# A change to a kernel

A Trainium2 kernel in raw Bass. Each change is traced through the code before it is run; then its result is given, and at the end why.

## The inputs

From the reference program:

~~~python
kernel_name = 'mk_seq_preln_d2_jaxref_r8_991cf0'
~~~

The reference program's inputs, by name, type and shape:

~~~text
L0_attn_x: float32 [1, 2048, 128]
L0_attn_in_proj_w: float32 [128, 512]
L0_attn_conv_w: float32 [256, 1, 4]
L0_attn_conv_b: float32 [256]
L0_attn_x_proj_w: float32 [256, 33]
L0_attn_dt_w: float32 [1, 256]
L0_attn_dt_b: float32 [256]
L0_attn_A_log: float32 [256, 16]
L0_attn_D_param: float32 [256]
L0_attn_out_proj_w: float32 [256, 128]
L0_ffn_shared_w1: float32 [512, 128]
L0_ffn_shared_w2: float32 [128, 512]
L0_ffn_experts_w1: float32 [8, 512, 128]
L0_ffn_experts_w2: float32 [8, 128, 512]
L0_ffn_gate_w: float32 [8, 128]
L1_attn_Wq_w: float32 [128, 128]
L1_attn_Wq_b: float32 [128]
L1_attn_Wk_w: float32 [128, 128]
L1_attn_Wk_b: float32 [128]
L1_attn_Wv_w: float32 [128, 128]
L1_attn_Wv_b: float32 [128]
L1_attn_convq_w: float32 [128, 128, 3]
L1_attn_convq_b: float32 [128]
L1_attn_convk_w: float32 [128, 128, 3]
L1_attn_convk_b: float32 [128]
L1_attn_qproj_w: float32 [128, 256]
L1_attn_qproj_b: float32 [128]
L1_attn_kproj_w: float32 [128, 256]
L1_attn_kproj_b: float32 [128]
L1_attn_tau1_w: float32 [256, 1, 3]
L1_attn_tau1_b: float32 [256]
L1_attn_tau2_w: float32 [16, 256, 1]
L1_attn_tau2_b: float32 [16]
L1_attn_del1_w: float32 [256, 1, 3]
L1_attn_del1_b: float32 [256]
L1_attn_del2_w: float32 [16, 256, 1]
L1_attn_del2_b: float32 [16]
L1_attn_out_w: float32 [128, 128]
L1_attn_out_b: float32 [128]
L1_ffn_W1: float32 [8, 128, 512]
L1_ffn_b1: float32 [8, 512]
L1_ffn_W2: float32 [8, 512, 128]
L1_ffn_b2: float32 [8, 128]
~~~

## The kernel

This version passes the check below. Parts that the changes do not touch are left out, as marked.

~~~python
from contextlib import ExitStack
import concourse.bass as bass
import numpy as np
from concourse import mybir
ALU = mybir.AluOpType
ACT = mybir.ActivationFunctionType
AX = mybir.AxisListType
F32 = mybir.dt.float32
BF16 = mybir.dt.bfloat16
T = 2048
NB = T // 128
NH = 16
NG = 16
C = 512
NS = 64
E20 = float(np.float32(np.exp(20.0)))
# ... lines 17 to 23 left out
    def wait_ge(self, sem, value):
        if value > self.past.get(sem.name, 0):
            self.past[sem.name] = value
            self.e.wait_ge(sem, value)
# ... lines 28 to 37 left out
def pull(gen, n=1):
    for _ in range(n):
        if gen is not None and next(gen, 0) == 0:
            return None
    return gen
# ... lines 43 to 45 left out
def idle(n):
    for _ in range(n):
        yield
def scan_order(p):
    first = p["prolog"](0)
    pull(first, 2)
    p["tables"]()
    drain(first)
    pgen = sgen = None
    for k in range(-2, NS + 1):
        if k >= 0 and k % 16 == 0 and k // 16 < 3:
            pgen = p["prolog"](k // 16 + 1)
        if k % 16 == 2 and k > 16:
            drain(sgen)
# ... lines 60 to 83 stand in the diff
            p["clamp"](k + 2)
        pull(pgen)
        pull(sgen)
        if k >= 17 and k % 16 == 1:
            p["collect"](k // 16 - 1)
        if 0 <= k - 1 < NS:
            p["sums"](k - 1)
# ... lines 91 to 93 left out
    drain(sgen)
    p["collect"](3)
    lgen = chain(p["later"](), p["combine"]())
    for _ in chain(p["epilog"](3), both(p["gates"](3), p["ffn"](3))):
        pull(lgen)
    drain(lgen)
def both(a, b):
    while next(a, 0) is None:
        yield
        next(b)
        yield
# ... lines 105 to 111 stand in the diff
            collect=nothing, sums=nothing)
HALVES = 32
LEAD_MAXIMA = 10
# ... lines 115 to 121 left out
ATT_IDLE = {name: lambda *_: None for name in (
    "first", "maxima", "finish", "score", "pv", "evac", "turn", "heads", "project", "normed", "flip", "gates", "bias",
# ... lines 124 to 195 left out
def build(nc, A, out):
    with ExitStack() as ctx:
        S = Signals(nc, ctx)
# ... lines 199 to 201 left out
        def bank(i):
            return PS[:, i, :]
        x_tok = sb("x_tok", [128, NB, 128])
        xnT = sb("xnT", [128, T + 2])
        XN = xnT[:, 1:T + 1]
        ident = sb("ident", [128, 128])
        cst = sb("cst", [128, 5])
# ... lines 209 to 217 left out
        t2w = sb("t2w", [128, 2, 128])
        d2w = sb("d2w", [128, 2, 16])
        bb = sb("bb", [128, 2, 128])
# ... lines 221 to 230 stand in the diff
            w_al = sa("w_al", [128, 2, 16])
            w_D = sa("w_D", [128, 2])
            w_out = sa("w_out", [128, 2, 128])
            Am = sa("Am", [128, 32])
            f_w1 = sa("f_w1", [128, 9, 512])
            f_w2 = sa("f_w2", [128, 9, 4, 128])
# ... lines 237 to 257 stand in the diff
            Cb = [sa(f"Cb{i}", [128, C])[:, :] for i in range(3)]
            TH = [sa(f"TH{i}", [128, C])[:, :] for i in range(3)]
            HB1 = [sa(f"HB{i}", [128, C])[:, :] for i in range(8)]
# ... lines 261 to 268 left out
            def sa(name, shape, dt=F32):
                return sb(name, shape, dt, ph)
# ... lines 271 to 313 left out
        def flat(v):
            return v.rearrange("p g c -> p (g c)")
# ... lines 316 to 319 left out
        X_IN, W_SCAN, W_FFN, W_ATT, W_BIAS = 16, 16 * 9, 16 * 12, 16 * 14, 16 * 2
# ... lines 321 to 330 left out
        def tensor_program(e):
# ... lines 332 to 336 left out
            def prolog(tc):
                ts = slice(512 * tc, 512 * tc + 512)
                Ux = U[tc % 3]
# ... lines 340 to 362 stand in the diff
                yield
                for g in range(2):
                    w.wait_ge(S("p_u"), 2 * tc + g + 1)
# ... lines 366 to 387 stand in the diff
                    w.wait_ge(S("xC"), k + 1)
                    if n == 0:
                        w.wait_ge(S("y"), 2 * (tc - 1) + g + 1)
                    e.matmul(bank(g), ident[:, :], wb[k % 3][:, g, :], start=(n == 0), stop=(n == 15)).then_inc(
                        S("mm_sum"), 1)
            def epilog(tc):
                Ux = U[tc % 3]
                yield
                w.wait_ge(S("yz"), 2 * tc + 2)
# ... lines 397 to 427 left out
            def ffn(tc):
                ts = slice(512 * tc, 512 * tc + 512)
                for x in range(9):
                    for j in range(4):
                        i = 36 * tc + 4 * x + j
                        w.wait_ge(S("hid"), i - 1)
                        e.matmul(bank(4 + i % 2), f_w1[:, x, 128 * j:128 * j + 128], XN[:, ts], start=True,
# ... lines 435 to 440 left out
                    yield
            def later():
                for tc in range(3):
# ... lines 444 to 450 stand in the diff
                for i, (cn, pn) in enumerate((("convq", "qproj"), ("convk", "kproj"))):
                    w.wait_ge(S("p_ln"), 7)
                    w.wait_ge(S("c_bias"), i)
# ... lines 454 to 457 left out
                    t.then_inc(S("mm_comb"), 1)
                    yield from idle(3)
                    w.wait_ge(S("c_evac"), i + 1)
# ... lines 461 to 467 stand in the diff
            transposes(0, xn3, S("p_tp"))
            evac = 0
            for i, wn in ((1, "Wk"), (0, "Wq")):
                for q in range(4):
# ... lines 472 to 474 left out
                    e.matmul(bank(2 + evac % 4), W[wn][:, :], XN[:, 512 * q:512 * q + 512], start=True,
# ... lines 476 to 599 left out
            def gates(q, m):
# ... lines 601 to 606 left out
            def bias(q, m):
                to = take_max(m)
                w.wait_ge(*freed(slot["gates"]))
# ... lines 610 to 632 left out
            attention_order(ATT_IDLE | dict(first=first, maxima=maxima, finish=finish, score=score, pv=pv, turn=turn,
                                            heads=heads, project=project, flip=flip, gates=gates, bias=bias, up=up,
                                            down=down))
        def scalar_program(e):
            w = Waits(e)
            w.wait_ge(S("d_scan"), W_SCAN)
            e.activation(Am[:, :], w_al[:, :, :].rearrange("p g n -> p (g n)"), ACT.Exp).then_inc(S("Am"), 1)
# ... lines 640 to 661 stand in the diff
                    w.wait_ge(S("yz"), 2 * (tc - 1))
                    e.activation(Zx[:, g, :], bank(7), ACT.Tanh, scale=0.5).then_inc(S("p_thz"), 1)
                    yield
# ... lines 665 to 677 stand in the diff
                    w.wait_ge(S("p_mm_dt"), i + 1)
                    w.wait_ge(S("p_dl"), i)
                    e.activation(vv[:, :], bank(7), ACT.Identity, bias=w_db[:, g:g + 1]).then_inc(S("p_vv"), 1)
                    w.wait_ge(S("p_u"), 2 * tc + 2)
                    e.activation(yy, bank(7), ACT.Abs, bias=w_db[:, g:g + 1]).then_inc(S("p_spa"), 1)
                    w.wait_ge(S("p_spa"), i + 1)
                    e.activation(yy, yy, ACT.Exp, scale=-1.0).then_inc(S("p_spe"), 1)
                    yield
                    for r in range(5):
                        w.wait_ge(S("const"), 7)
# ... lines 688 to 701 stand in the diff
                    w.wait_ge(S("p_dl"), 2 * tc + g + 1)
# ... lines 703 to 720 stand in the diff
                yield from idle(5)
                w.wait_ge(S("gt"), 18 * tc + 12)
                e.activation(mx[:, 2, :], mx[:, 2, :], ACT.Exp).then_inc(S("g_exp"), 1)
                yield from idle(4)
            def ffn(tc):
                for i in range(36 * tc, 36 * tc + 36):
                    w.wait_ge(S("mm_up"), i + 1)
                    w.wait_ge(S("hid"), i - 2)
                    e.activation(TH[i % 3], bank(4 + i % 2), ACT.Tanh, scale=0.5).then_inc(S("th"), 1)
                    yield
                yield from idle(5)
            def later():
                for tc in range(3):
                    yield from idle(4)
                    w.wait_ge(S("p_tp"), 4 + tc + 1)
                    e.activation(XN[:, 512 * tc:512 * tc + 512], bank(7), ACT.Copy).then_inc(S("p_ln"), 1)
                    yield
            def combine():
                for i, cn in enumerate(("convq", "convk")):
                    yield
                    w.wait_ge(S("mm_comb"), i + 1)
# ... lines 742 to 749 stand in the diff
            def template(slot):
                w.wait_ge(S("tmpl"), 7)
                e.activation(QP[:, slot, :, :], tmpl[:, :].unsqueeze(2).to_broadcast([128, 8, 512]),
                             ACT.Copy).then_inc(S("q_tmpl"), 1)
            template(0)
            template(1)
            for evac in range(8):
# ... lines 757 to 759 left out
                e.activation(PD[i][:, 1 + 512 * q:513 + 512 * q], bank(2 + q), ACT.Identity,
                             bias=cols[:, i:i + 1]).then_inc(S("proj"), 1)
            def conv(i):
                for q in range(4):
                    w.wait_ge(S("mm_conv"), 4 * (1 - i) + q + 1)
                    e.activation(C3[i][:, 512 * q:512 * q + 512], bank(2 + q), ACT.Identity,
                                 bias=cols[:, 4 + i:5 + i]).then_inc(S("conv"), 1)
            def gate(i):
                out_, bcol, M = ((tauR, cols[:, 6:7], 128), (delT, cols[0:16, 7:8], 16))[i]
                for q in range(4):
                    w.wait_ge(S("mm_gates"), 4 * i + q + 1)
                    e.activation(out_[:, 512 * q:512 * q + 512], bank(2 + q)[0:M, :], ACT.Sigmoid,
                                 bias=bcol).then_inc(S("gate"), 1)
# ... lines 773 to 779 left out
            def finish(G, m):
# ... lines 781 to 785 left out
                e.activation(nm, max_banks(m)[0:4, 0, :], ACT.Copy).then_inc(freed(m)[0], 1)
# ... lines 787 to 796 left out
            def heads(q, m):
                w.wait_ge(S("m_full"), m + 1)
                e.activation(att, max_banks(m)[:, 0, :], ACT.Copy).then_inc(freed(m)[0], 1)
            def flip(q, m):
                w.wait_ge(S("m_full"), m + 1)
                e.activation(XN[:, 512 * q:512 * q + 512], max_banks(m)[:, 0, :], ACT.Copy).then_inc(freed(m)[0], 1)
            def gates(q, m):
                w.wait_ge(S("m_full"), m + 1)
                e.activation(gT[:, :], max_banks(m)[0:8, 0, :], ACT.Copy).then_inc(freed(m)[0], 1)
            def up(i, s):
# ... lines 807 to 813 left out
                e.activation(HB3[i % 8], bank(s % 3), ACT.Relu, bias=h_b1[:, x % 8, j:j + 1]).then_inc(
# ... lines 815 to 818 left out
            attention_order(ATT_IDLE | dict(finish=finish, score=score, heads=heads, flip=flip,
                                            gates=gates, up=up, down=down))
        def vector_program(e):
            w = Waits(e)
# ... lines 823 to 831 stand in the diff
                yield
                w.wait_ge(S(pre + "_st"), 8 * i + 4)
# ... lines 834 to 836 left out
                e.tensor_scalar(rstd[:, st:st + 4], mv[:, st:st + 4, 1], 1e-5, None, ALU.add).then_inc(
                    S(pre + "_rs"), 1)
                yield from idle(2)
# ... lines 840 to 842 left out
                for b in range(4):
                    e.tensor_scalar(xn[:, b, :], x_tok[:, 4 * tc + b, :], mv[:, st + b, 0:1],
# ... lines 845 to 876 stand in the diff
                    w.wait_ge(S("p_thz"), 2 * tc + g + 1)
                    e.scalar_tensor_tensor(out=Zx[:, g, :], in0=Zx[:, g, :], scalar=1.0, in1=bank(7), op0=ALU.add,
# ... lines 879 to 898 stand in the diff
                    w.wait_ge(S("p_spe"), i + 1)
                    w.wait_ge(S("p_u"), 2 * tc + 2)
                    w.wait_ge(S("p_dl"), i)
                    e.tensor_scalar(pp_, yy, LEAD, None, ALU.mult).then_inc(S("p_pp"), 1)
                    for r, (_, im) in enumerate(PAIRS):
# ... lines 904 to 910 stand in the diff
                    w.wait_ge(S("p_vv"), i + 1)
                    w.wait_ge(S("a"), 32 * (tc - 1))
                    e.scalar_tensor_tensor(out=Dx[:, g, :], in0=vv[:, :], scalar=0.0, in1=pp_, op0=ALU.max,
                                           op1=ALU.add).then_inc(S("p_dl"), 1)
                    yield
            def clamp(k):
# ... lines 917 to 940 stand in the diff
                Ux = U[tc % 3]
                for g in range(2):
                    w.wait_ge(S("mm_sum"), 2 * (16 * tc + 15) + g + 1)
                    w.wait_ge(S("p_du"), 2 * tc + g + 1)
                    e.scalar_tensor_tensor(out=Ux[:, g, :], in0=Ux[:, g, :], scalar=w_D[:, g:g + 1], in1=bank(g),
                                           op0=ALU.mult, op1=ALU.add).then_inc(S("y"), 1)
            def epilog(tc):
                Ux, Zx = U[tc % 3], ZS[tc % 2]
                for g in range(2):
                    w.wait_ge(S("y"), 2 * tc + g + 1)
                    w.wait_ge(S("p_z"), 2 * tc + 2)
                    e.scalar_tensor_tensor(out=Ux[:, g, :], in0=Ux[:, g, :], scalar=0.5, in1=Zx[:, g, :], op0=ALU.mult,
                                           op1=ALU.mult).then_inc(S("yz"), 1)
                yield from idle(4)
                xs = x_tok[:, 4 * tc:4 * tc + 4, :].rearrange("p b d -> p (b d)")
                w.wait_ge(S("mm_out"), tc + 1)
                e.tensor_tensor(xs, xs, bank(6), ALU.add).then_inc(S("x_res"), 1)
# ... lines 958 to 964 left out
            def gates(tc):
                n = 18 * tc
                def bc(v):
                    return v.unsqueeze(2).to_broadcast([128, 4, 8])
                def first_max(n, mv_, onehot):
                    e.tensor_reduce(mv_, lg[:, :, :], AX.X, ALU.max).then_inc(S("gt"), 1)
                    w.wait_ge(S("gt"), n + 1)
# ... lines 972 to 978 stand in the diff
                    yield
                    w.wait_ge(S("gt"), n + 4)
                    e.tensor_tensor(onehot, tmp[:, :, :], bc(mx[:, 2, :]), ALU.is_equal).then_inc(S("gt"), 1)
# ... lines 982 to 984 left out
                e.scalar_tensor_tensor(out=lg[:, :, :], in0=oh[:, :, :], scalar=-3.0e38, in1=lg[:, :, :], op0=ALU.mult,
                                       op1=ALU.add).then_inc(S("gt"), 1)
# ... lines 987 to 990 left out
                e.tensor_tensor(mx[:, 2, :], mx[:, 1, :], mx[:, 0, :], ALU.subtract).then_inc(S("gt"), 1)
                yield from idle(2)
                w.wait_ge(S("g_exp"), tc + 1)
                e.tensor_scalar(mx[:, 3, :], mx[:, 2, :], 2.0, 2.0, ALU.mult, ALU.add).then_inc(S("gt"), 1)
# ... lines 995 to 997 left out
                e.tensor_tensor(mx[:, 2, :], mx[:, 2, :], mx[:, 3, :], ALU.mult).then_inc(S("gt"), 1)
                yield
                e.tensor_tensor(oh[:, :, :], oh[:, :, :], bc(mx[:, 3, :]), ALU.mult).then_inc(S("gt"), 1)
                w.wait_ge(S("gt"), n + 15)
                e.tensor_tensor(G[:, :, :], G[:, :, :], bc(mx[:, 2, :]), ALU.mult).then_inc(S("gt"), 1)
                w.wait_ge(S("gt"), n + 17)
                e.tensor_tensor(G[:, :, :], G[:, :, :], oh[:, :, :], ALU.add).then_inc(S("gt"), 1)
                yield from idle(2)
            def hide(i):
                w.wait_ge(S("th"), i + 1)
                w.wait_ge(S("mm_down"), 4 * (i // 4 - 1))
                e.scalar_tensor_tensor(out=HB1[i % 8], in0=TH[i % 3], scalar=1.0, in1=bank(4 + i % 2), op0=ALU.add,
                                       op1=ALU.mult).then_inc(S("hid"), 1)
            def add_expert(tc, x):
                n = 4 * (9 * tc + x)
                for b in range(4):
# ... lines 1014 to 1018 left out
                    e.scalar_tensor_tensor(out=xs, in0=bank(6)[:, 128 * b:128 * b + 128],
                                           scalar=G[:, b, x - 1:x] if x else 0.5, in1=xs, op0=ALU.mult,
                                           op1=ALU.add).then_inc(S("x_ffn"), 1)
            def ffn(tc):
# ... lines 1023 to 1035 left out
            def later():
                for tc in range(3):
                    w.wait_ge(S("x_ffn"), 36 * (tc + 1))
                    w.wait_ge(S("p_pp"), 48)
                    yield from norm(4 + tc, tc, xn1, 4 * (tc % 2), "p")
            def combine():
                for i, (cn, pn) in enumerate((("convq", "qproj"), ("convk", "kproj"))):
                    yield from idle(2)
                    w.wait_ge(S("c_evac"), i + 1)
                    e.tensor_tensor(W[cn][:, 1, :], W[cn][:, 1, :], W[pn][:, 0, :], ALU.add).then_inc(S("c_w"), 1)
                    yield from idle(2)
                    w.wait_ge(S("mm_cbias"), i + 1)
                    e.tensor_tensor(cols[:, 4 + i:5 + i], cols[:, 4 + i:5 + i], bank(7)[:, 0:1], ALU.add).then_inc(
                        S("c_bias"), 1)
                    yield
            scan_order(IDLE | dict(prolog=prolog, clamp=clamp, scanP=scanP, mulW=mulW, scanX=scanX, collect=collect,
                                   epilog=epilog, gates=gates, ffn=ffn, later=later, combine=combine))
            meet(e, w, "dve")
            drain(norm(7, 3, xn3, 0, "p"))
            for i in range(2):
                for g in range(2):
# ... lines 1057 to 1060 left out
                    e.tensor_scalar(c, xnT[:, 0:T], t1w[:, i, g, 0:1], t1w[:, i, g, 3:4], ALU.mult, ALU.add).then_inc(
                        S("t1"), 1)
                    for j in (1, 2):
                        w.wait_ge(S("t1"), n + j)
                        e.scalar_tensor_tensor(out=c, in0=xnT[:, j:j + T], scalar=t1w[:, i, g, j:j + 1], in1=c,
                                               op0=ALU.mult, op1=ALU.add).then_inc(S("t1"), 1)
# ... lines 1067 to 1143 left out
            def project(q, m):
                xs = x_tok[:, 4 * q:4 * q + 4, :]
                w.wait_ge(S("m_full"), m + 1)
                e.tensor_tensor(xs, xs, max_banks(m)[:, 0, :].rearrange("p (b d) -> p b d", b=4), ALU.add).then_inc(
                    freed(m)[0], 1)
                w.wait_ge(*freed(m))
                e.tensor_tensor(xs, xs, bb[:, 1:2, :].to_broadcast([128, 4, 128]), ALU.add).then_inc(S("x_att"), 1)
# ... lines 1151 to 1155 left out
            def flip(q, m):
# ... lines 1157 to 1160 left out
                e.tensor_tensor(s_, xn4[:, :, 0], xn4[:, :, 1], ALU.add).then_inc(S("h_cnt"), 1)
                def count(dst, src, m, n):
# ... lines 1163 to 1166 left out
                    e.tensor_reduce(dst, c16[:, :, 0:m], AX.X, ALU.add).then_inc(S("h_cnt"), 1)
                count(a_, s_, 16, n + 1)
                w.wait_ge(S("h_cnt"), n + 3)
                e.tensor_scalar(s_, s_, -1.0, None, ALU.mult).then_inc(S("h_cnt"), 1)
                count(b_, s_, 16, n + 4)
                w.wait_ge(S("h_cnt"), n + 6)
                e.tensor_tensor(tr, a_, b_, ALU.subtract).then_inc(S("h_cnt"), 1)
                w.wait_ge(S("h_cnt"), n + 7)
                e.tensor_scalar(a_, tr, 16.0, 0.125, ALU.add, ALU.mult).then_inc(S("h_cnt"), 1)
                count(b_, a_, 4, n + 8)
                w.wait_ge(S("h_cnt"), n + 10)
                e.scalar_tensor_tensor(out=tr, in0=b_, scalar=-8.0, in1=tr, op0=ALU.mult, op1=ALU.add).then_inc(
                    S("h_cnt"), 1)
                w.wait_ge(S("h_cnt"), n + 11)
                e.tensor_scalar(tr, tr, 16.0, None, ALU.add).then_inc(S("h_cnt"), 1)
# ... lines 1182 to 1187 left out
                e.tensor_tensor(Gq, Gq, G2[:, :, :], ALU.add).then_inc(S("h_gate"), 1)
                w.wait_ge(S("h_gate"), 4 * q + 3)
                e.tensor_scalar(Gq, Gq, 0.5, None, ALU.mult).then_inc(S("h_gate"), 1)
            def bias(q, m):
                xs = x_tok[:, 4 * q:4 * q + 4, :].rearrange("p b d -> p (b d)")
                w.wait_ge(S("m_full"), m + 1)
                e.tensor_tensor(xs, xs, max_banks(m)[:, 0, :], ALU.add).then_inc(freed(m)[0], 1)
                slot["bias", q] = m
            def down(d, m):
# ... lines 1197 to 1201 left out
                w.wait_ge(*freed(slot["x", b] if x % 8 else slot["bias", q]))
                e.scalar_tensor_tensor(out=xs, in0=max_banks(m)[:, 0, 0:128],
                                       scalar=Gh[:, 4 * q + b, x % 8:x % 8 + 1], in1=xs, op0=ALU.mult,
                                       op1=ALU.add).then_inc(freed(m)[0], 1)
                slot["x", b] = m
            slot = {}
            attention_order(ATT_IDLE | dict(first=first, maxima=maxima, finish=finish, evac=evac, turn=turn,
                                            project=project, normed=normed, flip=flip, bias=bias, down=down))
        def gpsimd_program(e):
            w = Waits(e)
            e.memset(ident[:, :], 0.0).then_inc(S("const"), 1)
            w.wait_ge(S("const"), 1)
            e.affine_select(out=ident[:, :], in_=ident[:, :], compare_op=ALU.not_equal, fill=1.0, base=0,
                            pattern=[[-1, 128]], channel_multiplier=1).then_inc(S("const"), 1)
# ... lines 1216 to 1241 stand in the diff
                    w.wait_ge(S("p_u"), 2 * tc + g + 1)
                    w.wait_ge(S("wB"), 16 * (tc - 1))
                    e.tensor_tensor(DU[tc % 2][:, g, :], DL[tc % 2][:, g, :], U[tc % 3][:, g, :], ALU.mult).then_inc(
                        S("p_du"), 1)
# ... lines 1246 to 1252 stand in the diff
                                ALU.mult).then_inc(S("wB"), 1)
# ... lines 1254 to 1260 stand in the diff
                    e.tensor_copy(hl[:, :].rearrange("p (g n) -> p g n", g=2)[:, :, n:n + 1],
                                  pb[k % 2][:, :, C - 1:C]).then_inc(S("hl"), 1)
            def epilog(tc):
                yield from idle(6)
                power(tc, 8 + 4 * (tc % 2), "e")
                yield from idle(6)
            def later():
                for tc in range(3):
                    yield
                    power(4 + tc, 4 * (tc % 2), "p")
                    yield from idle(4)
            scan_order(IDLE | dict(tables=tables, prolog=prolog, mulB=mulB, mulC=mulC, epilog=epilog, later=later))
# ... lines 1273 to 1278 left out
            for n, p in enumerate((48, 49, 50, 112, 113, 114)):
                w.wait_ge(S("tmpl"), n + 1)
                e.affine_select(out=tmpl[:, :], in_=tmpl[:, :], compare_op=ALU.not_equal, fill=1.0, base=-p,
                                pattern=[[0, 1]], channel_multiplier=1).then_inc(S("tmpl"), 1)
            e.memset(KS[:, :, :].bitcast(mybir.dt.uint32), 0x3F803F80).then_inc(S("ones"), 1)
# ... lines 1284 to 1292 left out
            def finish(G, m):
# ... lines 1294 to 1299 left out
                e.tensor_tensor(n1, nm, n3[:, 0, :], ALU.subtract).then_inc(S("n3"), 1)
# ... lines 1301 to 1303 left out
                e.tensor_tensor(n2, n1, n3[:, 1, :], ALU.subtract).then_inc(S("n3"), 1)
                w.wait_ge(S("n3"), 5 * G + 4)
                e.tensor_copy(n3[:, 2, :], n2).then_inc(S("n3"), 1)
            attention_order(ATT_IDLE | dict(finish=finish, project=lambda q, m: power(q, 4 * q, "h")))
        def sync_program(e):
# ... lines 1309 to 1316 stand in the diff
            e.dma_start(w_dt[32:33, :], A["L0_attn_dt_w"]).then_inc(S("d_scan"), 16)
            e.dma_start(w_db[:, :], A["L0_attn_dt_b"]).then_inc(S("d_scan"), 16)
            e.dma_start(w_al[:, :, :], A["L0_attn_A_log"].rearrange("(g p) n -> p g n", p=128)).then_inc(
                S("d_scan"), 16)
            e.dma_start(w_D[:, :], A["L0_attn_D_param"]).then_inc(S("d_scan"), 16)
            e.dma_start(w_out[:, :, :], A["L0_attn_out_proj_w"].rearrange("(g p) n -> p g n", p=128)).then_inc(
                S("d_scan"), 16)
            e.dma_start(f_g[:, :], A["L0_ffn_gate_w"]).then_inc(S("d_ffn"), 16)
            e.dma_start(f_w1[:, 0, :], A["L0_ffn_shared_w1"]).then_inc(S("d_ffn"), 16)
            e.dma_start(f_w1[:, 1:9, :], A["L0_ffn_experts_w1"].rearrange("e d h -> d e h")).then_inc(S("d_ffn"), 16)
            e.dma_start(f_w2[:, 0, :, :], A["L0_ffn_shared_w2"].rearrange("(k p) d -> p k d", p=128)).then_inc(
# ... lines 1328 to 1331 left out
            for nm_ in ("Wq", "Wk", "Wv", "out"):
                e.dma_start(W[nm_][:, :], A[f"L1_attn_{nm_}_w"]).then_inc(S("d_att"), 16)
            for nm_ in ("convq", "convk"):
                e.dma_start(W[nm_][:, :, :], A[f"L1_attn_{nm_}_w"]).then_inc(S("d_att"), 16)
            for nm_ in ("qproj", "kproj"):
                e.dma_start(W[nm_][:, :, :], A[f"L1_attn_{nm_}_w"].rearrange("(g p) n -> p g n", p=128)).then_inc(
                    S("d_att"), 16)
            e.dma_start(cols[:, :], A["cols"]).then_inc(S("d_att"), 16)
            e.dma_start(t1w[:, :, :, :], A["t1w"]).then_inc(S("d_att"), 16)
            e.dma_start(t2w[:, :, :], A["L1_attn_tau2_w"].rearrange("(p g) n -> p g n", g=2)).then_inc(S("d_att"), 16)
# ... lines 1342 to 1347 stand in the diff
                e.dma_start(sc[3 + k, :, :], kp[k]).then_inc(S("d_sk"), 16)
            w.wait_ge(S("d_sk"), 48)
            w.wait_ge(S("ones"), 1)
# ... lines 1351 to 1382 left out
            e.dma_start(h_b1[:, :, :], A["L1_ffn_b1"]).then_inc(S("d_bias"), 16)
            e.dma_start(h_b2[:, :], A["L1_ffn_b2"]).then_inc(S("d_bias"), 16)
# ... lines 1385 to 1396 left out
            def weights(x):
                e.dma_start(hw1[x], A["L1_ffn_W1"][x]).then_inc(S("d_exp"), 16)
                e.dma_start(hw2[x].rearrange("p (k d) -> p k d", k=4),
                            A["L1_ffn_W2"][x].rearrange("(k p) d -> p k d", p=128)).then_inc(S("d_exp"), 16)
# ... lines 1401 to 1427 left out
def kernel(**inputs):
    import numpy as _np
    import concourse.bacc as _bacc
    from concourse import mybir as _mybir
# ... lines 1432 to 1438 stand in the diff
    lay["L0_ffn_experts_w1"] = a["L0_ffn_experts_w1"].transpose(0, 2, 1)
    lay["L0_ffn_experts_w2"] = a["L0_ffn_experts_w2"].transpose(0, 2, 1)
    lay["L0_ffn_gate_w"] = a["L0_ffn_gate_w"].T
    for n in ("Wq_w", "Wk_w", "Wv_w", "out_w", "qproj_w", "kproj_w"):
        lay["L1_attn_" + n] = a["L1_attn_" + n].T
    for n in ("convq_w", "convk_w"):
        lay["L1_attn_" + n] = a["L1_attn_" + n].transpose(0, 2, 1)
    rep = _np.repeat(a["L1_attn_tau2_b"], 8)
    lay["cols"] = _np.stack([lay.pop("L1_attn_" + n) for n in ("Wq_b", "Wk_b", "convq_b", "convk_b", "qproj_b",
                                                              "kproj_b")]
                            + [rep, _np.pad(lay.pop("L1_attn_del2_b"), (0, 112))], axis=1)
# ... lines 1450 to 1466 left out
~~~

## The check

Each version is built for the chip and then run in the instruction-level simulator with its race detector on. The run must end, and the outputs must be finite and agree with the reference within bounds. A version can fail by a data race, a semaphore race, a deadlock, NaN or inf, wrong values, a read of memory that it has not written, or a refusal by the build. The simulator fills memory that was never written with NaN and refuses most reads of bytes that still belong to an earlier tile. The race detector takes semaphore waits and drains, with what follows from them, as order. Queue order serves between TensorE's matmuls and transposes, except in the row-tile case below; on another engine it does not order a compute instruction's write after an earlier compute instruction's read, whatever the distance. It also counts as data races, when nothing orders them, two engines on one PSUM bank and 32-partition quadrant, reads included; two matmuls from different row tiles of one tiling mode into one bank and quadrant; and two Pool instructions in which different Q7 cores both read or both write the same 16 partitions, the cores being counted from each operand's start partition. A wait on an engine's compute instruction covers its earlier compute instructions. Most reads of SBUF or PSUM bytes last written under another tensor's name are refused, padding included.

## Change 1, to the kernel above

~~~diff
--- before.py
+++ after.py
@@ -60,24 +60,29 @@
             tc = k // 16 - 1
             sgen = chain(p["epilog"](tc), both(p["gates"](tc), p["ffn"](tc)))
         wide = 2 <= k % 16 < 8
+        inside = 0 <= k < NS
         if k + 2 < NS:
             p["rows"](k + 2)
-        if 0 <= k < NS:
-            p["mulW"](k)
+        if inside:
+            p["scanP"](k, 0)
         pull(pgen)
-        pull(sgen, 2)
+        pull(sgen)
+        if inside:
+            p["mulW"](k, 0)
         if 0 <= k + 1 < NS:
             p["mulB"](k + 1)
         pull(pgen)
         if wide:
             pull(sgen)
-        if 0 <= k < NS:
+        if inside:
             p["scanX"](k, 0)
-        if 0 <= k + 1 < NS:
-            p["scanP"](k + 1)
+            p["scanP"](k, 1)
         pull(pgen)
         pull(sgen)
-        if 0 <= k < NS:
+        if inside:
+            p["mulW"](k, 1)
+        pull(sgen)
+        if inside:
             p["scanX"](k, 1)
             p["mulC"](k)
         if k + 2 < NS:
@@ -105,7 +110,7 @@
     yield from b
 def nothing(*_):
     pass
-PROLOG, NORM, EPILOG, GATES, FFN = 46, 5, 12, 9, 41
+PROLOG, NORM, EPILOG, GATES, FFN = 35, 5, 12, 9, 41
 IDLE = dict(prolog=lambda tc: idle(PROLOG), epilog=lambda tc: idle(EPILOG), gates=lambda tc: idle(GATES),
             ffn=lambda tc: idle(FFN), later=lambda: idle(3 * NORM), combine=lambda: idle(10), tables=nothing,
             rows=nothing, mulW=nothing, mulB=nothing, scanX=nothing, scanP=nothing, mulC=nothing, clamp=nothing,
@@ -221,10 +226,11 @@
         with ExitStack() as ph:
             def sa(name, shape, dt=F32):
                 return sb(name, shape, dt, ph)
-            sel = sa("sel", [96, 32, 128], BF16)
             w_in = sa("w_in", [128, 512])
-            w_cv = sa("w_cv", [128, 2, 4])
-            w_cb = sa("w_cb", [128, 2])
+            w_cv = sa("w_cv", [128, 4, 256])
+            w_cb = sa("w_cb", [1, 256])
+            ones = sa("ones", [1, C])
+            starts = sa("starts", [128, C])
             w_xp = sa("w_xp", [128, 2, 33])
             w_dt = sa("w_dt", [33, 256])
             w_db = sa("w_db", [128, 2])
@@ -237,21 +243,16 @@
             f_g = sa("f_g", [128, 8])
             hl = sa("hl", [128, 32])
             xn1 = sa("xn1", [128, 4, 128])
-            xin = sa("xin", [128, 2, C + 3])
             cv = sa("cv", [128, 2, C])
             row = sa("row", [33, C])
-            s16 = sa("s16", [32, C], BF16)
-            sr1 = sa("sr1", [32, C])
             vv = sa("vv", [128, C])
             pp_, yy = cv[:, 0, :], cv[:, 1, :]
-            sq = xn1[:, :, :].rearrange("p b d -> p (b d)")
+            bc = nc.dram_tensor("bc", [4, 32, C], F32, kind="Internal").ap()
             U = [sa(f"U{i}", [128, 2, C]) for i in range(3)]
             ZS = [sa(f"ZS{i}", [128, 2, C]) for i in range(2)]
             DL = [sa(f"DL{i}", [128, 2, C]) for i in range(2)]
             DU = [sa(f"DU{i}", [128, 2, C]) for i in range(2)]
-            S3 = [sa(f"S3{i}", [96, C], BF16) for i in range(2)]
             ab = [sa(f"ab{i}", [128, 2, C])[:, :, :] for i in range(3)]
-            rb = [sa(f"rb{i}", [128, 2, C])[:, :, :] for i in range(2)]
             wb = [sa(f"wb{i}", [128, 2, C])[:, :, :] for i in range(3)]
             pb = [sa(f"pb{i}", [128, 2, C])[:, :, :] for i in range(2)]
             Bb = [sa(f"Bb{i}", [128, C])[:, :] for i in range(3)]
@@ -340,23 +341,27 @@
                 yield from idle(4)
                 w.wait_ge(S("const"), 2)
                 w.wait_ge(S("p_xn"), 4 * tc + 4)
-                w.wait_ge(S("p_spa"), 2 * tc)
+                w.wait_ge(S("p_pp"), 12 * tc)
                 transposes(7, xn1, S("p_tp"))
                 yield
                 for g in range(2):
-                    w.wait_ge(S("d_scan"), W_SCAN)
+                    gs = slice(128 * g, 128 * g + 128)
+                    w.wait_ge(S("const"), 9)
+                    w.wait_ge(S("half_w"), 2)
                     w.wait_ge(S("p_ln"), tc + 1)
-                    w.wait_ge(S("p_xin"), 2 * tc + g)
-                    e.matmul(bank(7), w_in[:, 128 * g:128 * g + 128], XN[:, ts], start=True, stop=True).then_inc(
-                        S("p_mm_x"), 1)
-                    yield from idle(4)
-                yield from idle(1)
-                yield from idle(2)
+                    w.wait_ge(S("p_u"), 2 * tc + g)
+                    e.matmul(bank(7), w_cb[0:1, gs], ones[0:1, :], start=True, stop=False)
+                    for back in range(4):
+                        n = 0 if tc else back
+                        t = e.matmul(bank(7)[:, n:C], w_cv[:, 3 - back, gs],
+                                     XN[:, 512 * tc - back + n:512 * tc - back + C], start=False, stop=(back == 3))
+                    t.then_inc(S("p_mm_x"), 1)
+                    yield
                 for g in range(2):
                     if g:
                         w.wait_ge(S("p_z"), 2 * tc + 1)
                     else:
-                        w.wait_ge(S("p_xin"), 2 * tc + 2)
+                        w.wait_ge(S("p_u"), 2 * tc + 2)
                     e.matmul(bank(7), w_in[:, 256 + 128 * g:384 + 128 * g], XN[:, ts], start=True, stop=True).then_inc(
                         S("p_mm_z"), 1)
                     yield
@@ -366,22 +371,13 @@
                     w.wait_ge(S("p_z"), 2 * tc + 2)
                     t = e.matmul(bank(7)[0:33, :], w_xp[:, g, :], Ux[:, g, :], start=(g == 0), stop=(g == 1))
                 t.then_inc(S("p_mm_row"), 1)
-                yield from idle(3)
+                yield
                 for g in range(2):
                     w.wait_ge(S("p_row"), tc + 1)
-                    w.wait_ge(S("p_spa"), 2 * tc + g)
+                    w.wait_ge(S("p_pp"), 12 * tc + 6 * g)
                     e.matmul(bank(7), w_dt[32:33, 128 * g:128 * g + 128], row[32:33, :], start=True,
                              stop=True).then_inc(S("p_mm_dt"), 1)
                     yield from idle(12)
-            def rows(k):
-                tc, n = divmod(k, 16)
-                w.wait_ge(S("tables"), 4)
-                w.wait_ge(S("p_s3"), 5 * tc + 5)
-                w.wait_ge(S("p_mid"), tc + 1)
-                w.wait_ge(S("Bb"), k)
-                e.matmul(bank(2), sel[:, n, :], S3[tc % 2][:, :], start=True, stop=True).then_inc(S("mm_B"), 1)
-                w.wait_ge(S("Cb"), k)
-                e.matmul(bank(3), sel[:, 16 + n, :], S3[tc % 2][:, :], start=True, stop=True).then_inc(S("mm_C"), 1)
             def sums(k):
                 tc, n = divmod(k, 16)
                 for g in range(2):
@@ -444,7 +440,7 @@
                     yield from idle(4)
                     w.wait_ge(S("p_xn"), 4 * (4 + tc) + 4)
                     w.wait_ge(S("p_ln"), 4 + tc)
-                    w.wait_ge(S("p_spa"), 8)
+                    w.wait_ge(S("p_pp"), 48)
                     transposes(7, xn1, S("p_tp"))
                     yield
             def combine():
@@ -461,7 +457,7 @@
                     e.matmul(bank(7)[:, 0:1], W[pn][:, 1, :], cols[:, 2 + i:3 + i], start=True, stop=True).then_inc(
                         S("mm_cbias"), 1)
                     yield from idle(2)
-            scan_order(IDLE | dict(prolog=prolog, rows=rows, sums=sums, epilog=epilog, ffn=ffn, later=later,
+            scan_order(IDLE | dict(prolog=prolog, sums=sums, epilog=epilog, ffn=ffn, later=later,
                                    combine=combine))
             meet(e, w, "pe")
             w.wait_ge(S("p_xn"), 32)
@@ -640,22 +636,15 @@
             w.wait_ge(S("Am"), 1)
             e.mul(Am[:, :], Am[:, :], -1.0).then_inc(S("Am"), 1)
             def prolog(tc):
-                Ux, Zx, Sx = U[tc % 3], ZS[tc % 2], S3[tc % 2]
+                Ux, Zx = U[tc % 3], ZS[tc % 2]
                 yield from idle(4)
                 w.wait_ge(S("p_tp"), tc + 1)
                 e.activation(XN[:, 512 * tc:512 * tc + 512], bank(7), ACT.Copy).then_inc(S("p_ln"), 1)
                 yield
                 for g in range(2):
                     w.wait_ge(S("p_mm_x"), 2 * tc + g + 1)
-                    w.wait_ge(S("p_conv"), 8 * tc)
-                    w.wait_ge(S("p_halo"), 2 * tc + 1)
-                    e.activation(xin[:, g, 3:3 + C], bank(7), ACT.Copy).then_inc(S("p_xin"), 1)
-                    yield from idle(4)
-                yield
-                for g in range(2):
-                    w.wait_ge(S("p_conv"), 8 * tc + 4 * g + 4)
                     w.wait_ge(S("mm_out"), tc - 2)
-                    e.activation(Ux[:, g, :], cv[:, g, :], ACT.Tanh).then_inc(S("p_th"), 1)
+                    e.activation(Ux[:, g, :], bank(7), ACT.Tanh).then_inc(S("p_th"), 1)
                     yield
                 for g in range(2):
                     w.wait_ge(S("p_mm_z"), 2 * tc + g + 1)
@@ -665,13 +654,8 @@
                 yield
                 w.wait_ge(S("p_mm_row"), tc + 1)
                 w.wait_ge(S("p_mm_dt"), 2 * tc)
-                w.wait_ge(S("p_s3"), 5 * tc)
+                w.wait_ge(S("d_bc"), 16 * tc)
                 e.activation(row[0:33, :], bank(7)[0:33, :], ACT.Copy).then_inc(S("p_row"), 1)
-                yield
-                yield
-                w.wait_ge(S("p_s3"), 5 * tc + 3)
-                w.wait_ge(S("mm_C"), 16 * (tc - 1))
-                e.activation(Sx[32:64, :], s16[:, :], ACT.Copy).then_inc(S("p_mid"), 1)
                 yield
                 for g in range(2):
                     i = 2 * tc + g
@@ -688,14 +672,11 @@
                         w.wait_ge(S("p_spe"), i + 1)
                         if r:
                             w.wait_ge(S("p_pp"), 6 * i + 1 + r)
-                        e.activation(sq, yy, ACT.Square, bias=cst[:, r:r + 1]).then_inc(S("p_sq"), 1)
+                        e.activation(bank(7), yy, ACT.Square, bias=cst[:, r:r + 1]).then_inc(S("p_sq"), 1)
                         yield from idle(2)
                     yield
             def rows(k):
                 tc, n = divmod(k, 16)
-                w.wait_ge(S("mm_B"), k + 1)
-                w.wait_ge(S("wB"), k - 2)
-                e.activation(Bb[k % 3], bank(2), ACT.Copy).then_inc(S("Bb"), 1)
                 for g in range(2):
                     c = 16 * g + n
                     w.wait_ge(S("Am"), 2)
@@ -703,18 +684,10 @@
                     w.wait_ge(S("sX"), 2 * (k - 2))
                     e.activation(ab[k % 3][:, g, :], DL[tc % 2][:, g, :], ACT.Exp, scale=Am[:, c:c + 1]).then_inc(
                         S("a"), 1)
-                w.wait_ge(S("mm_C"), k + 1)
-                w.wait_ge(S("xC"), k - 2)
-                e.activation(Cb[k % 3], bank(3), ACT.Copy).then_inc(S("Cb"), 1)
-            def clamp(k):
-                a, r = flat(ab[k % 3]), flat(rb[k % 2])
-                w.wait_ge(S("clamp"), k + 1)
-                w.wait_ge(S("sP"), k - 1)
-                w.wait_ge(S("tables"), 6)
-                e.mul(r[:, 0:2 * C:32], a[:, 0:2 * C:32], E20).then_inc(S("r"), 1)
             def epilog(tc):
                 yield from idle(9)
                 w.wait_ge(S("e_tp"), tc + 1)
+                w.wait_ge(S("p_mm_x"), 2 * min(tc + 2, 4))
                 e.activation(XN[:, 512 * tc:512 * tc + 512], bank(6), ACT.Copy).then_inc(S("e_ln"), 1)
                 yield from idle(3)
             def gates(tc):
@@ -742,8 +715,7 @@
                     e.activation(W[cn][:, :, :].rearrange("p j n -> p (j n)"), bank(7)[:, 0:384], ACT.Copy).then_inc(
                         S("c_evac"), 1)
                     yield from idle(4)
-            scan_order(IDLE | dict(prolog=prolog, rows=rows, clamp=clamp, epilog=epilog, gates=gates, ffn=ffn,
-                                   later=later, combine=combine))
+            scan_order(IDLE | dict(prolog=prolog, rows=rows, epilog=epilog, gates=gates, ffn=ffn, later=later, combine=combine))
             meet(e, w, "act")
             w.wait_ge(S("p_tp"), 8)
             e.activation(XN[:, 1536:2048], bank(0), ACT.Copy).then_inc(S("p_ln"), 1)
@@ -823,9 +795,12 @@
             e.memset(xnT[:, 0:1], 0.0).then_inc(S("edge"), 1)
             e.memset(xnT[:, T + 1:T + 2], 0.0).then_inc(S("edge"), 1)
             w.wait_ge(S("d_scan"), W_SCAN)
-            for v in (w_cv[:, :, :].rearrange("p g k -> p (g k)"), w_cb[:, :]):
-                e.tensor_scalar(v, v, 0.5, None, ALU.mult).then_inc(S("half_w"), 1)
-            e.memset(xin[:, :, 0:3], 0.0).then_inc(S("p_halo"), 1)
+            e.scalar_tensor_tensor(out=w_cv[:, :, :], in0=w_cv[:, :, :], scalar=0.5,
+                                   in1=w_in[:, 0:256].unsqueeze(1).to_broadcast([128, 4, 256]), op0=ALU.mult,
+                                   op1=ALU.mult).then_inc(S("half_w"), 1)
+            e.tensor_scalar(w_cb[:, :], w_cb[:, :], 0.5, None, ALU.mult).then_inc(S("half_w"), 1)
+            w.wait_ge(S("const"), 11)
+            e.tensor_copy(bank(2), starts[:, :]).then_inc(S("starts"), 1)
             def norm(i, tc, xn, st, pre):
                 for b in range(4):
                     e.bn_stats(st6[:, st + b, :], x_tok[:, 4 * tc + b, :]).then_inc(S(pre + "_st"), 1)
@@ -845,32 +820,13 @@
                                     rstd[:, st + b:st + b + 1], ALU.subtract, ALU.mult).then_inc(S(pre + "_xn"), 1)
                 yield from idle(2)
             def prolog(tc):
-                Ux, Zx, Dx, Sx = U[tc % 3], ZS[tc % 2], DL[tc % 2], S3[tc % 2]
+                Ux, Zx, Dx = U[tc % 3], ZS[tc % 2], DL[tc % 2]
                 w.wait_ge(S("d_x"), X_IN)
-                w.wait_ge(S("p_pp"), 12 * tc)
                 yield from norm(tc, tc, xn1, 4 * (tc % 2), "p")
-                if tc:
-                    w.wait_ge(S("p_conv"), 8 * tc)
-                    for g in range(2):
-                        e.tensor_copy(xin[:, g, 0:3], xin[:, g, C:C + 3]).then_inc(S("p_halo"), 1)
-                for g in range(2):
-                    yield
-                    w.wait_ge(S("p_xin"), 2 * tc + g + 1)
-                    w.wait_ge(S("p_halo"), 2 * tc + 1)
-                    w.wait_ge(S("half_w"), 2)
-                    w.wait_ge(S("p_dl"), 2 * tc)
-                    e.tensor_scalar(cv[:, g, :], xin[:, g, 0:C], w_cv[:, g, 0:1], w_cb[:, g:g + 1], ALU.mult,
-                                    ALU.add).then_inc(S("p_conv"), 1)
-                    for j in range(1, 4):
-                        yield
-                        w.wait_ge(S("p_conv"), 8 * tc + 4 * g + j)
-                        e.scalar_tensor_tensor(out=cv[:, g, :], in0=xin[:, g, j:j + C], scalar=w_cv[:, g, j:j + 1],
-                                               in1=cv[:, g, :], op0=ALU.mult, op1=ALU.add).then_inc(S("p_conv"), 1)
-                yield
                 for g in range(2):
                     yield
                     w.wait_ge(S("p_th"), 2 * tc + g + 1)
-                    e.scalar_tensor_tensor(out=Ux[:, g, :], in0=Ux[:, g, :], scalar=1.0, in1=cv[:, g, :], op0=ALU.add,
+                    e.scalar_tensor_tensor(out=Ux[:, g, :], in0=Ux[:, g, :], scalar=1.0, in1=bank(7), op0=ALU.add,
                                            op1=ALU.mult).then_inc(S("p_u"), 1)
                 for g in range(2):
                     yield
@@ -879,20 +835,6 @@
                                            op1=ALU.mult).then_inc(S("p_z"), 1)
                 yield
                 yield
-                w.wait_ge(S("p_row"), tc + 1)
-                w.wait_ge(S("mm_C"), 16 * (tc - 1))
-                e.tensor_copy(Sx[0:32, :], row[0:32, :]).then_inc(S("p_s3"), 1)
-                w.wait_ge(S("p_s3"), 5 * tc + 1)
-                e.tensor_tensor(sr1[:, :], row[0:32, :], Sx[0:32, :], ALU.subtract).then_inc(S("p_s3"), 1)
-                yield
-                w.wait_ge(S("p_s3"), 5 * tc + 2)
-                w.wait_ge(S("p_mid"), tc)
-                e.tensor_copy(s16[:, :], sr1[:, :]).then_inc(S("p_s3"), 1)
-                w.wait_ge(S("p_s3"), 5 * tc + 3)
-                e.tensor_tensor(sr1[:, :], sr1[:, :], s16[:, :], ALU.subtract).then_inc(S("p_s3"), 1)
-                yield
-                w.wait_ge(S("p_s3"), 5 * tc + 4)
-                e.tensor_copy(Sx[64:96, :], sr1[:, :]).then_inc(S("p_s3"), 1)
                 for g in range(2):
                     i = 2 * tc + g
                     yield
@@ -904,7 +846,7 @@
                         yield
                         w.wait_ge(S("p_pp"), 6 * i + r + 1)
                         w.wait_ge(S("p_sq"), 5 * i + r + 1)
-                        e.scalar_tensor_tensor(out=pp_, in0=sq, scalar=im * im, in1=pp_, op0=ALU.add,
+                        e.scalar_tensor_tensor(out=pp_, in0=bank(7), scalar=im * im, in1=pp_, op0=ALU.add,
                                                op1=ALU.mult).then_inc(S("p_pp"), 1)
                         yield
                     w.wait_ge(S("p_pp"), 6 * i + 6)
@@ -917,24 +859,23 @@
                 a = flat(ab[k % 3])
                 w.wait_ge(S("a"), 2 * k + 2)
                 e.tensor_scalar(a, a, 1.0, 1e-8, ALU.min, ALU.max).then_inc(S("clamp"), 1)
-            def scanP(k):
+            def scanP(k, g):
                 w.wait_ge(S("clamp"), k + 1)
-                w.wait_ge(S("r"), k + 1)
-                w.wait_ge(S("hl"), min(k - 1, 48))
-                w.wait_ge(S("xC"), k - 1)
-                e.tensor_tensor_scan(out=flat(pb[k % 2]), data0=flat(ab[k % 3]), data1=flat(rb[k % 2]), initial=0.0,
-                                     op0=ALU.mult, op1=ALU.max).then_inc(S("sP"), 1)
-            def mulW(k):
-                v = flat(wb[k % 3])
-                w.wait_ge(S("sP"), k + 1)
+                w.wait_ge(S("starts"), 1)
+                w.wait_ge(S("sX"), 2 * k + g)
+                e.tensor_tensor_scan(out=bank(3), data0=bank(2), data1=ab[k % 3][:, g, :], initial=0.0, op0=ALU.max,
+                                     op1=ALU.mult).then_inc(S("sP"), 1)
+            def mulW(k, g):
+                w.wait_ge(S("sP"), 2 * k + g + 1)
                 w.wait_ge(S("wB"), k + 1)
-                e.scalar_tensor_tensor(out=v, in0=flat(pb[k % 2]), scalar=1.0, in1=v, op0=ALU.min,
+                e.scalar_tensor_tensor(out=bank(3), in0=bank(3), scalar=1.0, in1=wb[k % 3][:, g, :], op0=ALU.min,
                                        op1=ALU.mult).then_inc(S("mW"), 1)
             def scanX(k, g):
                 tc, n = divmod(k, 16)
-                w.wait_ge(S("mW"), k + 1)
-                w.wait_ge(S("hl"), k - 15)
-                e.tensor_tensor_scan(out=pb[k % 2][:, g, :], data0=ab[k % 3][:, g, :], data1=wb[k % 3][:, g, :],
+                w.wait_ge(S("mW"), 2 * k + g + 1)
+                w.wait_ge(S("hl"), max(k - 15, min(k - 1, 48)))
+                w.wait_ge(S("xC"), k - 1)
+                e.tensor_tensor_scan(out=pb[k % 2][:, g, :], data0=ab[k % 3][:, g, :], data1=bank(3),
                                      initial=hl[:, 16 * g + n:16 * g + n + 1] if tc else 0.0, op0=ALU.mult,
                                      op1=ALU.add).then_inc(S("sX"), 1)
             def collect(tc):
@@ -972,7 +913,7 @@
                     e.tensor_tensor(tmp[:, :, :], lg[:, :, :], bc(mv_), ALU.is_equal).then_inc(S("gt"), 1)
                     yield
                     w.wait_ge(S("gt"), n + 2)
-                    w.wait_ge(S("tables"), 14)
+                    w.wait_ge(S("tables"), 8)
                     e.tensor_tensor(tmp[:, :, :], tmp[:, :, :], rank[:, :, :], ALU.mult).then_inc(S("gt"), 1)
                     w.wait_ge(S("gt"), n + 3)
                     e.tensor_reduce(mx[:, 2, :], tmp[:, :, :], AX.X, ALU.max).then_inc(S("gt"), 1)
@@ -1216,26 +1157,21 @@
             for i, (re_, _) in enumerate(PAIRS):
                 e.memset(cst[:, i:i + 1], -re_).then_inc(S("const"), 1)
             e.memset(mhalf[:, :], -0.5).then_inc(S("const"), 1)
-            w.wait_ge(S("const"), 8)
+            e.memset(ones[:, :], 1.0).then_inc(S("const"), 1)
+            e.memset(starts[:, :], 0.0).then_inc(S("const"), 1)
+            w.wait_ge(S("const"), 10)
+            e.memset(starts[:, 0:C:32], E20).then_inc(S("const"), 1)
             def power(i, st, pre):
                 w.wait_ge(S(pre + "_rs"), i + 1)
                 e.tensor_tensor(rstd[:, st:st + 4], rstd[:, st:st + 4], mhalf[:, 0:4], ALU.pow).then_inc(
                     S(pre + "_pw"), 1)
             def tables():
-                e.memset(sel[:, :, :], 0.0).then_inc(S("tables"), 1)
-                for k in range(3):
-                    w.wait_ge(S("tables"), k + 1)
-                    e.affine_select(out=sel[:, :, :], in_=sel[:, :, :], compare_op=ALU.not_equal, fill=1.0,
-                                    base=-32 * k, pattern=[[-1, 32], [0, 128]], channel_multiplier=1).then_inc(
-                        S("tables"), 1)
-                for i in range(2):
-                    e.memset(rb[i], 0.0).then_inc(S("tables"), 1)
                 for x in range(8):
                     e.memset(rank[:, :, x], 8.0 - x).then_inc(S("tables"), 1)
             def prolog(tc):
                 yield
                 power(tc, 4 * (tc % 2), "p")
-                yield from idle(21)
+                yield from idle(10)
                 for g in range(2):
                     yield from idle(11)
                     w.wait_ge(S("p_dl"), 2 * tc + g + 1)
@@ -1246,7 +1182,7 @@
                     yield
             def mulB(k):
                 tc = k // 16
-                w.wait_ge(S("Bb"), k + 1)
+                w.wait_ge(S(f"d_B{k % 3}"), 16 * (k // 3 + 1))
                 w.wait_ge(S("mm_sum"), 2 * (k - 2))
                 w.wait_ge(S("p_du"), 2 * tc + 2)
                 e.tensor_tensor(wb[k % 3], DU[tc % 2][:, :, :], Bb[k % 3].unsqueeze(1).to_broadcast([128, 2, C]),
@@ -1254,7 +1190,7 @@
             def mulC(k):
                 tc, n = divmod(k, 16)
                 w.wait_ge(S("sX"), 2 * k + 2)
-                w.wait_ge(S("Cb"), k + 1)
+                w.wait_ge(S(f"d_C{k % 3}"), 16 * (k // 3 + 1))
                 e.tensor_tensor(wb[k % 3], pb[k % 2], Cb[k % 3].unsqueeze(1).to_broadcast([128, 2, C]),
                                 ALU.mult).then_inc(S("xC"), 1)
                 if tc < 3:
@@ -1309,8 +1245,7 @@
             w = Waits(e)
             e.dma_start(x_tok[:, :, :], A["L0_attn_x"].rearrange("o (b p) d -> p (o b) d", p=128)).then_inc(S("d_x"), 16)
             e.dma_start(w_in[:, :], A["L0_attn_in_proj_w"]).then_inc(S("d_scan"), 16)
-            e.dma_start(w_cv[:, :, :], A["L0_attn_conv_w"].rearrange("(g p) o k -> p g (o k)", p=128)).then_inc(
-                S("d_scan"), 16)
+            e.dma_start(w_cv[:, :, :], A["conv_taps"].partition_broadcast(128)).then_inc(S("d_scan"), 16)
             e.dma_start(w_cb[:, :], A["L0_attn_conv_b"]).then_inc(S("d_scan"), 16)
             e.dma_start(w_xp[:, :, :], A["L0_attn_x_proj_w"].rearrange("(g p) n -> p g n", p=128)).then_inc(
                 S("d_scan"), 16)
@@ -1342,6 +1277,19 @@
             e.dma_start(d2w[:, :, :], A["L1_attn_del2_w"].rearrange("(p g) n -> p g n", g=2)).then_inc(S("d_att"), 16)
             e.dma_start(bb[:, 0, :], A["L1_attn_Wv_b"].partition_broadcast(128)).then_inc(S("d_att"), 16)
             e.dma_start(bb[:, 1, :], A["L1_attn_out_b"].partition_broadcast(128)).then_inc(S("d_att"), 16)
+            def prolog(tc):
+                yield from idle(10)
+                w.wait_ge(S("p_row"), tc + 1)
+                e.dma_start(bc[tc], row[0:32, :]).then_inc(S("d_bc"), 16)
+                yield from idle(25)
+            def rows(k):
+                tc, n = divmod(k, 16)
+                w.wait_ge(S("d_bc"), 16 * (tc + 1))
+                w.wait_ge(S("wB"), k - 2)
+                e.dma_start(Bb[k % 3], bc[tc, n, :].partition_broadcast(128)).then_inc(S(f"d_B{k % 3}"), 16)
+                w.wait_ge(S("xC"), k - 2)
+                e.dma_start(Cb[k % 3], bc[tc, 16 + n, :].partition_broadcast(128)).then_inc(S(f"d_C{k % 3}"), 16)
+            scan_order(IDLE | dict(prolog=prolog, rows=rows))
             meet(e, w, "sp")
             w.wait_ge(S("k_parts"), 5)
             for k in range(3):
@@ -1432,7 +1380,9 @@
     from concourse.bass_utils import run_bass_kernel_spmd as _run
     a = {k: _np.asarray(v) for k, v in inputs.items()}
     lay = dict(a)
-    for n in ("L0_attn_conv_b", "L0_attn_dt_b", "L0_attn_D_param"):
+    lay["conv_taps"] = lay.pop("L0_attn_conv_w")[:, 0, :].T
+    lay["L0_attn_conv_b"] = a["L0_attn_conv_b"].reshape(1, 256)
+    for n in ("L0_attn_dt_b", "L0_attn_D_param"):
         lay[n] = a[n].reshape(2, 128).T
     lay["L0_ffn_shared_w1"] = a["L0_ffn_shared_w1"].T
     lay["L0_ffn_shared_w2"] = a["L0_ffn_shared_w2"].T
~~~

### Trace

1. The hunks, in order.
- `scan_order`: scanP and mulW split per g, scanP moved into iteration k; the sgen pulls are redistributed.
- `PROLOG` 46 to 35.
- Allocations: sel, xin, s16, sr1, S3, rb, sq go; w_cv [128,4,256], w_cb [1,256], ones, starts and DRAM `bc` come.
- PE prolog: the conv becomes five matmuls into bank 7; `rows` goes; waits on p_spa become p_pp.
- ACT: tanh reads bank 7, Square writes bank 7, Bb/Cb copies and clamp go, epilog gains a p_mm_x wait.
- DVE: folded conv weights, `starts` copied to bank 2, P scan in bank 3, conv and split blocks removed.
- Pool: const to 11, tables to 8, new waits d_B/d_C.
- SP: DMA of row to bc and broadcasts to Bb/Cb. Host: conv_taps, conv_b.

2. Space. Removed per partition: sel 8192, xin 4120, S3 2048, s16 1024, sr1 2048, rb 8192 bytes. Added: about 4064 + 1016 + 2048 + 2048. SBUF shrinks.

3. Are the weights ready and right? The d_scan DMAs are still nine, so W_SCAN = 144 holds. DVE waits for it, forms 0.5·tap·w_in in place, halves w_cb, and half_w reaches 2. PE waits half_w 2, which also carries d_scan for w_in, w_xp and w_dt. `const` counts 2 + 5 + 1 = 8 for mhalf, 9 ones, 10 starts, 11 the strided E20; PE's wait of 9 covers ones. Tap 3-back pairs with a shift of back, matching the old xin[:, g, j:j+C] with a three-column halo.

4. Conv accumulation. The bias matmul has start=True over all 512 columns, so every bit is set. For tc=0, back=3: out columns 3:512, rhs XN[0:509], both 509 wide. For tc=1, back=3: XN[509:1021], 512 wide. For tc=3 it is XN[1533:2045]. Every start=False matmul adds. Is K=1 then K=128 a row-tile conflict? The bias sits at row 0 in a smaller tile and the others take the full array, so these are not two row tiles of one mode. The K=1 matmul at partition 32 (dt) is separated from them by semaphores.

5. Could XN block tc-1 be overwritten before prolog(tc) reads its tail? Only `e_ln` does that early, and it now waits `2 * min(tc + 2, 4)`: for tc=0 that is 4, prolog(1)'s conv finished; for tc=2 it is 8; for tc=3 it is 8. Prolog(1) starts at k=0 and epilog(0) at k=18, so the wait is reachable.

6. Bank 7 handover. Conv g=1 waits p_u 2tc+1, and that DVE read itself followed p_th, the tanh read. z waits p_u 2tc+2, and the x_proj matmul waits p_z 2tc+2. ACT reads vv and Abs; Exp waits p_spa, Square waits p_spe, so its write follows both reads. Square r≥1 waits p_pp 6i+1+r: for i=0, r=1 that is 2, meaning the multiply plus the first product, which read bank 7. DVE waits p_sq. dt for g=1 waits p_pp 12tc+6, the last read of g=0; transposes wait 12tc. One fp32 bank of 512 elements each time, and each DVE instruction has one PSUM tensor.

7. DVE lost `p_pp 12*tc` before norm. Can norm(tc) write xn1 while PE still transposes it? sq no longer lies in xn1. DVE's own prolog(tc-1) waited p_th, which follows p_mm_x, which follows the transposes on PE. Ordered.

8. The P scan. The old form was max(a·s, r), with r = a·E20 every 32 columns. The new form is max(starts, s)·a, equal because a>0 and s≥0. At the g=1 boundary, initial 0 and starts[0]=E20 give the same result as the flat scan, since s ≤ E20. Each instruction has only one PSUM tensor input: bank 2 for scanP, bank 3 for mulW and scanX.

9. Bank 3 turns, k=0: scanP(0,0) needs sX 0, sP=1, mulW needs 1, mW=1, scanX needs 1, sX=1; scanP(0,1) needs sX 1, sP=2, mW=2, sX=2. k=63 starts at sX 126 and ends at 128. Every same-engine reuse is semaphored. Bank 2 is written once, followed by starts≥1, and that copy waits const 11.

10. pb, ab, wb. scanX(k) writes pb[k%2] after xC k-1, which is mulC(k-2), and hl k-1 capped at 48. At k=63, max(48,48)=48. ab[k%3] is rewritten after sX 2(k-2), so scanX(k-3,1) has finished. mulW only reads wb now; mulC waits sX 2k+2, after both mulWs. mulB(k) waits mm_sum 2(k-2), after sums(k-3).

11. DMA path. row is read by SP after p_row tc+1; ACT rewrites row after d_bc 16tc and p_mm_dt 2tc. The next d_bc DMA therefore cannot overlap the previous one. Bb[k%3] is loaded after wB k-2 (mulB(k-3) finished), Cb after xC k-2. Each of d_B0..2 and d_C0..2 has one DMA in flight: k=0 gives 16, k=3 gives 32, k=63 gives 352 on slot 0. The Trainium skill's rule of one semaphore per in-flight slot is kept. Rows n and 16+n match the old sel rows.

12. Could the new schedule deadlock? Yields: DVE 5+2+2+2+24=35, ACT 4+1+2+2+1+1+24=35, Pool 1+10+24=35, SP 10+25=35. PE shows 4+1+2+2+1+1+24=35 too. By segment: conv 5 and 6, p_u 6 and 7, z 7 and 8, p_z 8 and 9, row 10, SP's DMA 10, Exp 11, DVE's product 12. Each wait points to the same or an earlier segment. Three pulls an iteration finish prolog(1) near k=12, before rows(16) at k=14. rows(k) on SP waits only on iterations k-3 and earlier.

13. Leftovers. `tables` now counts 8 and the gates wait is 8. U is rewritten by tanh after mm_out tc-2, which follows yz, y and p_du. The local `bc(v)` in gates does not shadow `bc` in sync. Left-out users of bank 7 or removed semaphores cannot be checked.

14. Weighing: no fault is found. The riskiest new access is Square writing bank 7 between matmuls; PE's `p_pp` waits of 12tc and 12tc+6g close it. The forecast is a pass, with left-out lines and the builder's acceptance of a scan into PSUM as the remaining risk.

Verdict before the run: it passes the check (chance of passing: 82 in 100).

### Result

The version deadlocked.

~~~text
DeadlockException: Deadlock detected!
simulate(): machine quiescent with 45 timeline(s) still parked — deadlock:
  core 0 I-12366: parked on SemWait { wait: SyncWait { sync_type: semaphore, id: 170, ant_name: Some("p_thz"), wait_mode: sem_ge_imm, wait_value: Some(5), wait_reg: None }, receive_overhead_ns: 7 }
  core 0 I-16352: parked on SemWait { wait: SyncWait { sync_type: semaphore, id: 177, ant_name: Some("sX"), wait_mode: sem_ge_imm, wait_value: Some(38), wait_reg: None }, receive_overhead_ns: 8 }
  core 0 I-17067: parked on SemWait { wait: SyncWait { sync_type: semaphore, id: 111, ant_name: Some("p_row"), wait_mode: sem_ge_imm, wait_value: Some(3), wait_reg: None }, receive_overhead_ns: 0 }
  core 0 I-186: parked on SemWait { wait: SyncWait { sync_type: semaphore, id: 109, ant_name: Some("p_z"), wait_mode: sem_ge_imm, wait_value: Some(5), wait_reg: None }, receive_overhead_ns: 29 }
[cut]
~~~

## Trying a fix

`p_thz` 5 is the Vector engine's wait in `prolog(2)`, g = 0; `p_z` 5 is TensorE's, `p_row` 3 is SP's, and `sX` 38 fits Pool's `mulC(18)`. The list is cut before ScalarE. `scan_order` prints four `pull(pgen)` per iteration, one after `clamp`, against the three of step 12. From k = 16, ScalarE reaches its z tanh at pull 8, in k = 17, and waits for `yz` 2. The Vector engine reaches `p_thz` 5 at pull 9, the first of k = 18. `epilog(0)`, which raises `yz`, starts with the `pull(sgen)` just after it: a cycle. Shortening the prolog, the PROLOG 46-to-35 rework, set it off. `prolog(3)` would meet it at k = 34. `yz` must precede pull 9; swapping two pulls does that for both chunks without lengthening any prolog.

~~~diff
--- before.py
+++ after.py
@@ -66,6 +66,6 @@
         if inside:
             p["scanP"](k, 0)
+        pull(sgen)
         pull(pgen)
-        pull(sgen)
         if inside:
             p["mulW"](k, 0)
~~~

The Vector engine now issues both `yz` products before it waits for `p_thz` 5; they need only `y` and `p_z` 2, already available. ScalarE then passes `yz` 2. At k = 34 the older `sgen` has had 70 pulls for about 62 steps, so its drain is empty and `yz` 4 follows likewise. No count or space changes. The remaining risks are left-out lines and a race or wrong value in parts that the deadlock kept from running. Chance of passing: 83 in 100.

The patched version passed the check.

The pass confirms the cycle and its cure: `epilog(0)` now starts before pull 9, without any extra wait. The patched version was not run on a chip. The two `ZS` buffers are kept, so ScalarE's `prolog(2)` still reaches its `yz` wait in k = 17 and holds back its later work until the Vector engine's k = 18. That early wait is another place to mend.

## Why change 1 failed

A wait on an in-order engine must not stand ahead of an instruction of that same engine on which its increment depends, here through ScalarE. The code's program order gives the rule. The old convolution block put nine more yields before the `p_thz` wait, so it came in the eighteenth pull, at k=20, after `epilog(0)` had begun. A chip would hang too: the Trainium skill's page on debugging hangs names unsatisfiable semaphore waits as a cause.

The trace in hindsight. Step 12 went wrong: "Each wait points to the same or an earlier segment." It compared segments only inside `prolog` and never tested ACT's `yz` wait, whose increment stands in `epilog`, another generator. No step visited that unchanged line, although removing nine DVE yields moved its consumer earlier.

Step 12's "Three pulls an iteration" hid the fault as well: at three, the ninth pull would be the last of k=18, after the first `pull(sgen)`. At the printed four it is the first, just ahead of it. Step 5 had already placed `epilog(0)` at k=18, and step 12's own figure for `p_z`, 8, gave the yields before the wait. The trip to try was tc=2, the first where `2 * (tc - 1)` is above zero; only `prolog(1)` was placed.

The memory checks in the other steps were not contradicted by the patched version's run, but they did not bear on this.

To carry over. When yields are added to or removed from a generator interleaved with others on an in-order engine, or its pulls are moved, recount at which pull each wait now falls, and compare it with the pull at which the other generator on that engine issues what the wait depends on, through other engines too. Try the first trip where the awaited value is above zero.
